# A change to a kernel

A Trainium2 kernel in raw Bass. Each change is traced through the code before it is run; then its result is given, and at the end why.

## The inputs

The reference program's inputs, by name, type and shape:

~~~text
L0_attn_x: float32 [8, 1024, 128]
L0_attn_Qw: float32 [128, 128]
L0_attn_Kw: float32 [128, 128]
L0_attn_Vw: float32 [128, 128]
L0_ffn_Wg: float32 [16, 128]
L0_ffn_bias_corr: float32 [16]
L0_ffn_W1: float32 [16, 64, 128]
L0_ffn_W2: float32 [16, 128, 64]
L0_ffn_Ws1: float32 [128, 128]
L0_ffn_Ws2: float32 [128, 128]
~~~

## The kernel

This version passes the check below. Parts that the changes do not touch are left out, as marked.

~~~python
from contextlib import ExitStack
import concourse.bass as bass
from concourse import mybir
F32 = mybir.dt.float32
F32R = mybir.dt.float32r
BF16 = mybir.dt.bfloat16
I32 = mybir.dt.int32
ALU = mybir.AluOpType
ACT = mybir.ActivationFunctionType
AX = mybir.AxisListType
P = 128
LN_EPS = 1e-5
# ... lines 13 to 21 left out
class FfnSems:
    def __init__(self, sem, tag):
# ... lines 24 to 28 left out
        self.xn2_done = sem(tag + "xn2_done")
        self.xnT_done = sem(tag + "xnT_done")
        self.xf_done = sem(tag + "xf_done")
        self.xhi_done = sem(tag + "xhi_done")
# ... lines 33 to 38 stand in the diff
        self.scw_done = sem(tag + "scw_done")
        self.scwT_done = sem(tag + "scwT_done")
        self.wT_done = sem(tag + "wT_done")
        self.w_stored = sem(tag + "w_stored")
# ... lines 43 to 51 left out
class AttentionSems:
    def __init__(self, sem):
# ... lines 54 to 62 left out
        self.qlo_done = sem("a_qlo_done")
        self.sc_done = sem("a_sc_done")
        self.max_done = sem("a_max_done")
        self.exp_done = sem("a_exp_done")
        self.tp_done = sem("a_tp_done")
        self.pT_done = sem("a_pT_done")
# ... lines 69 to 72 left out
        self.fin_done = sem("a_fin_done")
def macaron_kernel(nc, x, Qw, Kw, Vw, Wg, bias_corr, W1, W2, Ws1, Ws2, out):
    B, S, D = x.shape
    E, I, _ = W1.shape
    NT = B * S // P
    TG = 4
    GT = TG * P
    NG = NT // TG
    F = E * I + Ws1.shape[0]
    NCH = F // P
    NC = E * I // P
    QT = S // P
    EG = E // N_GRP
    UN = 2
    AHEAD = 4
# ... lines 88 to 90 left out
    PREP = 4
# ... lines 92 to 96 left out
    scratch = nc.dram_tensor("scratch", [2, NG, E, GT], F32, kind="Internal").ap()
    with ExitStack() as ctx:
        def sb(name, shape, dt=F32):
            return ctx.enter_context(nc.sbuf_tensor(name, shape, dt))
        def sem(name):
            return ctx.enter_context(nc.semaphore(name))
# ... lines 103 to 113 left out
        wgT = sb("wgT", [P, E])
# ... lines 115 to 135 left out
        x_f = sb("x_f", [P, UN, GT])
        x_hi = sb("x_hi", [P, UN, GT], F32R)
        x_lo = sb("x_lo", [P, UN, GT], F32R)
        scores = sb("scores", [P, UN, TG, E])
# ... lines 140 to 181 left out
        HQ = QT // 2
# ... lines 183 to 185 left out
        psum = ctx.enter_context(nc.psum_tensor("psum", [P, 8, 512], F32))
        up_ps = [psum[:, b, :] for b in range(HB)]
        o_ps = [psum[:, 3, :], psum[:, 4, :]]
        tr_ps = psum[:, 5, :]
        lg_ps = psum[:, 6, :]
        wT_ps = psum[:, 7, :]
        sc_ps = [psum[:, 0:2, :].rearrange("p a n -> p (a n)"), psum[:, 2:4, :].rearrange("p a n -> p (a n)")]
        tp_ps = psum[:, 4:6, :].rearrange("p a n -> p (a n)")
        misc_ps = psum[:, 6, :]
# ... lines 195 to 206 left out
        FF = [FfnSems(sem, "f0_"), FfnSems(sem, "f1_")]
        AT = AttentionSems(sem)
        def wait(eng, s, value):
            if not (isinstance(value, int) and value <= 0):
                eng.wait_ge(s, value)
        def nothing(step):
# ... lines 213 to 215 left out
        def _(sp):
# ... lines 217 to 221 left out
            sp.dma_start(bias_bc[:], bias_corr.rearrange("(a e) -> a e", a=1).broadcast_to([P, E])).then_inc(bias_in, 16)
# ... lines 223 to 228 left out
            def ffn(phase):
                F = FF[phase]
                def spread(n, u):
                    sp.wait_ge(F.wT_done, n + 1)
# ... lines 233 to 235 left out
                    if phase == 1 and isinstance(n, int) and n < UN:
                        if n == 0:
                            sp.wait_ge(FF[0].s_done, NG * NCH)
                        else:
                            sp.wait_ge(AT.u_done, 2 * B)
                    if not (isinstance(n, int) and n < 2):
                        sp.wait_ge(F.s_done, NCH * (n - 1) + 1)
                    for e in range(P // I):
                        src = scratch[phase, bass.ds(n, 1)].rearrange("n (c e) t -> (n e) c t", e=P // I)[e:e + 1]
                        sp.dma_start(wb[e * I:(e + 1) * I, u], src.broadcast_to([I, NC, GT])).then_inc(F.w_loaded, 16)
# ... lines 246 to 262 left out
            sp.wait_ge(stored, 16 * NG)
        @block.gpsimd
        def _(pool):
# ... lines 266 to 277 left out
            def inv_std(S_, n, var, out_, readers):
                pool.wait_ge(S_.var_done, n + 1)
                for r, count in readers:
                    wait(pool, r, count)
# ... lines 282 to 284 left out
            def ffn(F):
                def norm_root(g):
                    pool.wait_ge(F.wsum_done, g + 1)
                    wait(pool, F.scw_done, g)
# ... lines 289 to 314 left out
                def body(i, last):
                    for u in range(UN):
                        g = i * UN + u
                        for c in range(NCH):
                            j = u * NCH + c
                            if c == 0 and not last:
                                inv(g + PREP)
                            if c == 1 and not last:
                                norm_root(g + 2)
                            if c == 6 and not last:
                                x_lo_part(g + 2, u)
                            if last and F is FF[0] and j == 4:
                                attention_inv(0)
                            if not (last and j + AHEAD >= UN * NCH):
                                lo_part(i * (UN * NCH) + j + AHEAD, (j + AHEAD) % (UN * NCH))
# ... lines 330 to 339 left out
        def _(sc):
# ... lines 341 to 346 left out
            def normalise(F, g, t):
                if t == 0:
                    sc.wait_ge(F.shift_done, g + 1)
                    wait(sc, F.xnT_done, g)
                ins = nc.scalar.activation(xn[:, t, :], x_sb[:, bass.ds(g * TG + t, 1), :].rearrange("p t d -> p (t d)"),
                                           ACT.Identity, bias=shift[:, t:t + 1], scale=rstd[:, t:t + 1])
                if t == TG // 2 - 1:
                    ins.then_inc(F.xn_done, 1)
            def ffn(F, phase):
                def x_copy(g, u, src):
                    sc.wait_ge(F.xnT_done, g + 1)
                    wait(sc, F.xlo_done, g - 1)
                    wait(sc, F.lg_done, g - 1)
                    copy(x_f[:, u, :], src).then_inc(F.xf_done, 1)
                def x_hi_copy(g, u):
                    sc.wait_ge(F.xf_done, g + 1)
                    wait(sc, F.up_done, NCH * (g - 1))
# ... lines 364 to 374 stand in the diff
                    copy(wT[:], src[0:E, :]).then_inc(F.wT_done, 1)
                def oT_copy(g, u):
                    sc.wait_ge(F.down_done, NCH * (g + 1))
                    wait(sc, F.oTr_done, g)
                    copy(oT[:], o_ps[u]).then_inc(F.oT_copied, 1)
                def square(m, j):
                    sc.wait_ge(F.s_done, m + 1)
                    wait(sc, F.down_done, m + 1 - RING)
# ... lines 383 to 387 left out
                        normalise(F, n, t)
                def opening():
                    first_half(0)
# ... lines 391 to 403 stand in the diff
                    first_half(2)
# ... lines 405 to 427 stand in the diff
                    for u in range(UN):
                        g = i * UN + u
                        for c in range(NCH):
                            j = u * NCH + c
# ... lines 432 to 438 stand in the diff
                                x_hi_copy(g + 2, u)
                            if c == 7 and not last:
                                wT_copy(g + 2, wT_ps)
                            if c == 8 and not last:
                                x_copy(g + PREP, u, tr_ps)
# ... lines 444 to 454 stand in the diff
            def attention(close_ffn, start_ffn, lead_ffn):
                A = AT
                def z_hi_copy(b, u, half, src):
                    sc.wait_ge(A.t_done, 2 * b + half + 1)
                    copy(z_hi[:, u, half * 512:half * 512 + 512], src).then_inc(A.zhi_done, 1)
                def q_hi_copy(b, u, half, src):
                    sc.wait_ge(A.q_done, 2 * b + half + 1)
                    copy(q_hi[u][:, half * 512:half * 512 + 512], src).then_inc(A.qhi_done, 1)
                def uT_copy(b, half):
                    sc.wait_ge(A.u_done, 2 * b + half + 1)
                    wait(sc, A.out_done, 2 * (b - 1) + half + 1)
                    copy(uT[:, half, :], u_ps).then_inc(A.uT_done, 1)
                def exp(b, t, u):
                    m = QT * b + t
                    sc.wait_ge(A.max_done, m + 1)
                    wait(sc, A.tp_done, m + 1 - PR)
                    w = (t + 1) * P
                    nc.scalar.activation(prob[:, t % PR, 0:w], sc_ps[t % 2][:, 0:w], ACT.Exp, bias=nmax[:, u, t:t + 1],
                                         accum_out=rsum[:, u, t:t + 1]).then_inc(A.exp_done, 1)
                def pT_copy(b, t):
# ... lines 475 to 477 left out
                    if t % HQ == 0:
                        wait(sc, A.u_done, 2 * (b - 1) + half + 1)
                    copy(pT[half][:, 0:t + 1, q0:q0 + P],
                         tp_ps[:, 0:(t + 1) * P].rearrange("p (k q) -> p k q", q=P)).then_inc(A.pT_done, 1)
                def begin(k):
# ... lines 483 to 488 left out
                def body(i, first, last):
                    for u in range(UN):
                        b = i * UN + u
                        old = not (first and u == 0)
                        new = not (last and u == UN - 1)
                        for t in range(QT):
                            if t == 0 and not old:
                                close_ffn()
                            if t >= 2:
                                pT_copy(b, t - 2)
                            elif old:
                                pT_copy(b - 1, QT + t - 2)
                            if t == 7 and new:
                                q_hi_copy(b + 1, 1 - u, 0, misc_ps)
                            exp(b, t, u)
                            if t == 3:
                                q_hi_copy(b, u, 1, q_ps)
                            if t == 3 and old:
                                uT_copy(b - 1, 1)
                            if t == 0 and old:
                                uT_copy(b - 1, 0)
                            if t == 1 and old:
                                z_hi_copy(b, u, 1, z_ps)
                            if t == 5 and new:
                                z_hi_copy(b + 1, 1 - u, 0, misc_ps)
                            if last:
                                start_ffn(u * QT + t)
                def run():
                    body(0, True, False)
# ... lines 518 to 525 stand in the diff
                        lead_ffn(c)
                    uT_copy(B - 1, 1)
                    lead_ffn(AHEAD - 1)
                return begin, run
            def weights_hi(w):
                sc.wait_ge(wt_done, w + 1)
                src = wt_ps[w]
                flat = lambda a, k: a[:, 4 * k:4 * k + 4, :].rearrange("p c n -> p (c n)")
                if w < 2:
                    copy(flat(w1_hi, w), src).then_inc(wt_hi, 1)
                elif w < 4:
# ... lines 537 to 539 left out
                    copy(flat(w2_hi, w - 2), src).then_inc(wt_hi, 1)
                else:
                    copy(w1_hi[:, NC, :], src[:, 0:P])
                    copy(w2_hi[:, NC, :], src[:, P:2 * P])
                    copy(qkT[:].rearrange("p c n -> p (c n)"), src[:, 2 * P:4 * P]).then_inc(wt_hi, 1)
            def attention_matrix():
                copy(identb[:], ident[:]).then_inc(m_copied, 1)
                sc.wait_ge(m_done, 1)
                copy(m_f[:], wT_ps[:, 0:P], scale=float(D) ** -0.5).then_inc(m_copied, 1)
                sc.wait_ge(m_copied, 2)
                copy(m_hi[:], m_f[:]).then_inc(m_hi_done, 1)
            sc.wait_ge(const_done, 5)
            opening0, _, lead0, run0, close0 = ffn(FF[0], 0)
            _, start1, lead1, run1, close1 = ffn(FF[1], 1)
            opening0()
# ... lines 555 to 563 stand in the diff
            tt = nc.vector.tensor_tensor
            f32 = lambda ap: ap.bitcast(F32)
            v.wait_ge(const_done, 5)
            nc.vector.memset(cand[:, :, E:E + 4], ABSENT).then_inc(FF[0].stat, 1)
# ... lines 568 to 570 left out
            def weights_lo(w):
                v.wait_ge(wt_hi, w + 1)
                src = wt_ps[w]
                flat = lambda a, k: a[:, 4 * k:4 * k + 4, :].rearrange("p c n -> p (c n)")
                if w < 2:
                    tt(flat(w1_lo, w), src, f32(flat(w1_hi, w)), ALU.subtract).then_inc(wt_lo, 1)
                elif w < 4:
                    tt(flat(w2_lo, w - 2), src, f32(flat(w2_hi, w - 2)), ALU.subtract).then_inc(wt_lo, 1)
                else:
                    tt(w1_lo[:, NC, :], src[:, 0:P], f32(w1_hi[:, NC, :]), ALU.subtract)
                    tt(w2_lo[:, NC, :], src[:, P:2 * P], f32(w2_hi[:, NC, :]), ALU.subtract).then_inc(wt_lo, 1)
# ... lines 582 to 591 left out
            def norm_eps(S_, n, mv_, tiles, base):
                v.wait_ge(S_.stat, base + (n + 1) * (2 * tiles))
                nc.vector.tensor_scalar(mv_[:, 0:tiles, 1], mv_[:, 0:tiles, 1], LN_EPS, None, ALU.add).then_inc(S_.var_done, 1)
            def ffn(F, phase):
# ... lines 596 to 598 left out
                def norm_shift(g):
                    v.wait_ge(F.rstd_done, g + 1)
                    wait(v, F.xn_done, g)
                    wait(v, F.xn2_done, g)
# ... lines 603 to 606 left out
                def mean(g):
                    wait(v, F.shift_done, g)
                    norm_mean(F, g, bn, mv, TG, base)
                    norm_eps(F, g, mv, TG, base)
                def normalise(g, t):
                    v.wait_ge(F.shift_done, g + 1)
                    wait(v, F.xnT_done, g)
                    ins = nc.vector.tensor_scalar(xn[:, t, :], x_sb[:, bass.ds(g * TG + t, 1), :].rearrange("p t d -> p (t d)"),
                                                  rstd[:, t:t + 1], shift[:, t:t + 1], ALU.mult, ALU.add)
                    if t == TG - 1:
                        ins.then_inc(F.xn2_done, 1)
                def route(g, u, part):
                    done = [sum(STEPS[:part])]
                    score = scores[:, u]
                    def do(ins):
                        ins.then_inc(F.route, 1)
# ... lines 623 to 625 left out
                    def newton(part_):
                        if part_ == 0:
                            do(nc.vector.scalar_tensor_tensor(inv_u[:], inv[:], -0.5, score, ALU.mult, ALU.mult))
                        if part_ == 1:
                            do(tt(inv_w[:], inv_u[:], inv[:], ALU.mult))
                        if part_ == 2:
# ... lines 632 to 637 stand in the diff
                                                   ALU.mult, ALU.add))
                    if part == 1:
                        ch = choice[:].rearrange("p t (g e) -> p (t g) e", e=EG)
                        after(1)
# ... lines 642 to 703 left out
                    if part == 7:
# ... lines 705 to 708 left out
                        wait(v, F.scw_done, g)
                        do(nc.vector.scalar_tensor_tensor(chosen_root[:], marked[:, :, 0:E], PICKED, root[:], ALU.is_ge, ALU.mult))
                    if part == 8:
# ... lines 712 to 714 left out
                        nc.vector.tensor_scalar(wsum[:], wsum[:], ROUTE_EPS, 1.0 / ROUTE_SCALE,
                                                ALU.add, ALU.mult).then_inc(F.wsum_done, 1)
                    if part == 9:
                        v.wait_ge(F.norm_done, g + 1)
                        wait(v, F.scwT_done, g)
# ... lines 720 to 722 left out
                def gate(g, c, m, j, u):
# ... lines 724 to 726 left out
                    wait(v, F.sq_done, m + 1 - RING)
                    s_, h_ = s_sb[:, j % RING, :], up_ps[j % HB]
                    if c < NC:
                        ins = nc.vector.scalar_tensor_tensor(s_, h_, 0.0, wb[:, u, c, :], ALU.max, ALU.mult)
                    else:
                        ins = nc.vector.tensor_scalar(s_, h_, 0.0, None, ALU.max)
                    ins.then_inc(F.s_done, 1)
                def residual(g):
                    v.wait_ge(F.oTr_done, g + 1)
                    xs = x_sb[:, bass.ds(g * TG, TG), :].rearrange("p t d -> p (t d)")
                    nc.vector.scalar_tensor_tensor(xs, tr_ps, 0.5, xs, ALU.mult, ALU.add).then_inc(F.res_done, 1)
# ... lines 738 to 741 left out
                def route_parts(n, *parts):
                    for part in parts:
                        route(n, n % UN, part)
                def opening():
# ... lines 746 to 761 left out
                    route_parts(1, 0, 1)
# ... lines 763 to 765 left out
                    weights_lo(4)
                    route_parts(1, 2, 3, 4, 5, 6, 7, 8)
                    v.wait_ge(x_rest, 16)
                    stats(PREP, range(TG))
                    route_parts(1, 9)
                    v.wait_ge(m_hi_done, 1)
# ... lines 772 to 788 stand in the diff
                    start(17 + c)
                def body(i, first, last, extra):
                    for u in range(UN):
                        g = i * UN + u
                        for c in range(NCH):
                            j = u * NCH + c
                            m = i * (UN * NCH) + j
                            if j + AHEAD < UN * NCH:
                                gate(g + (c + AHEAD) // NCH, (c + AHEAD) % NCH, m + AHEAD, j + AHEAD, (j + AHEAD) // NCH)
                            elif not last:
                                gate(g + 1, (c + AHEAD) % NCH, m + AHEAD, (j + AHEAD) % (UN * NCH), 0)
                            if not last:
                                if c == 0:
                                    mean(g + PREP)
                                if c == 1:
                                    stats(g + PREP + 1, range(2))
                                if c == 3:
                                    stats(g + PREP + 1, range(2, TG))
                                    norm_shift(g + PREP)
                                if 3 <= c < 3 + TG // 2:
                                    normalise(g + PREP, c - 3 + TG // 2)
                                for part in ((7,), (8,), (), (), (9,), (), (), (), ())[c]:
                                    route(g + 2, u, part)
                                for part in ((), (), (), (0,), (1,), (2,), (3,), (4,), (5, 6))[c]:
                                    route(g + 3, 1 - u, part)
# ... lines 814 to 826 stand in the diff
            def attention(close_ffn, start_ffn, lead_ffn):
                A = AT
                def z_lo_part(b, u, half, src):
                    v.wait_ge(A.zhi_done, 2 * b + half + 1)
                    cs = slice(half * 512, half * 512 + 512)
                    tt(z_lo[:, u, cs], src, f32(z_hi[:, u, cs]), ALU.subtract).then_inc(A.zlo_done, 1)
                def q_lo_part(b, u, half, src):
                    v.wait_ge(A.qhi_done, 2 * b + half + 1)
                    cs = slice(half * 512, half * 512 + 512)
                    tt(q_lo[u][:, cs], src, f32(q_hi[u][:, cs]), ALU.subtract).then_inc(A.qlo_done, 1)
# ... lines 837 to 842 left out
                def mean(b):
                    wait(v, A.zn_done, 2 * b)
                    norm_mean(A, b, a_bn, a_mv, QT, 0)
                def normalise(b, u, half):
                    v.wait_ge(A.rstd_done, b + 1)
                    wait(v, A.u_done, 2 * (b - 1))
                    for t in range(half * HQ, (half + 1) * HQ):
                        ins = nc.vector.tensor_scalar(zn[:, u, t, :], x_sb[:, bass.ds(b * QT + t, 1), :].rearrange("p t d -> p (t d)"),
                                                      a_mv[:, t, 0:1], a_rstd[:, t:t + 1], ALU.subtract, ALU.mult)
                    ins.then_inc(A.zn_done, 1)
                def finish(b, u, half):
                    v.wait_ge(A.exp_done, QT * b + (half + 1) * HQ)
                    nc.vector.reciprocal(rinv[:, half, :], rsum[:, u, half * HQ:(half + 1) * HQ]).then_inc(A.rinv_done, 1)
                    v.wait_ge(A.out_done, 2 * b + half + 1)
                    v.wait_ge(A.rinv_done, 2 * b + half + 1)
                    for t in range(HQ):
                        xs = x_sb[:, bass.ds(b * QT + half * HQ + t, 1), :].rearrange("p t d -> p (t d)")
                        ins = nc.vector.scalar_tensor_tensor(xs, misc_ps[:, t * P:(t + 1) * P], rinv[:, half, t:t + 1], xs,
                                                             ALU.mult, ALU.add)
                    ins.then_inc(A.fin_done, 1)
                def begin(k):
# ... lines 864 to 882 left out
                def body(i, first, last):
                    for u in range(UN):
                        b = i * UN + u
                        old = not (first and u == 0)
                        new = not (last and u == UN - 1)
                        for t in range(QT):
                            if t == 5 and old:
                                finish(b - 1, 1 - u, 1)
                            row_max(b, t, u)
                            if t == 0 and not old:
                                close_ffn()
                                v.wait_ge(FF[0].res_done, NG)
                            if t < 2 and new:
                                stats(b + 1, t)
                            if t == 2 and old:
                                z_lo_part(b, u, 1, z_ps)
                                finish(b - 1, 1 - u, 0)
                            if t == 2 and new:
                                mean(b + 1)
                            if t == 3 and new:
                                norm_eps(A, b + 1, a_mv, QT, 0)
                            if t == 3:
                                q_lo_part(b, u, 1, q_ps)
                            if t == 3 and new:
                                normalise(b + 1, 1 - u, 0)
                            if t == 5 and new:
                                z_lo_part(b + 1, 1 - u, 0, misc_ps)
                                normalise(b + 1, 1 - u, 1)
                            if t == 7 and new:
                                q_lo_part(b + 1, 1 - u, 0, misc_ps)
                            if last:
                                start_ffn(u * QT + t)
                def run():
                    body(0, True, False)
                    with v.Fori(1, B // UN - 1) as i:
                        body(i, False, False)
                    body(B // UN - 1, False, True)
# ... lines 920 to 939 stand in the diff
            mm = nc.tensor.matmul
            def split3(out_, l_hi, l_lo, r_hi, r_lo, start=True, stop=True):
                mm(out_, l_hi, r_hi, start=start, stop=False)
                mm(out_, l_hi, r_lo, start=False, stop=False)
                return mm(out_, l_lo, r_hi, start=False, stop=stop)
            def weights_transpose(w):
                dst = wt_ps[w]
# ... lines 947 to 957 left out
                for c, src in enumerate(srcs):
                    ins = nc.tensor.transpose(dst[:, c * P:(c + 1) * P], src, ident[:])
                ins.then_inc(wt_done, 1)
            def attention_matrix():
                pe.wait_ge(wt_hi, N_SETS)
                pe.wait_ge(FF[0].wT_done, UN)
                mm(wT_ps[:, 0:P], qkT[:, 0, :], qkT[:, 1, :], start=True, stop=True).then_inc(m_done, 1)
            def ffn(F, phase):
                def xn_transpose(g, dst):
                    pe.wait_ge(F.xn_done, g + 1)
                    pe.wait_ge(F.xn2_done, g + 1)
# ... lines 969 to 979 stand in the diff
                    wait(pe, F.wT_done, g)
                    for t in range(TG):
                        ins = nc.tensor.transpose(dst[0:E, t * P:(t + 1) * P], scw[:, t, :], ident[:])
                    ins.then_inc(F.scwT_done, 1)
                def up(g, c, m, j, u):
                    if c == 0:
                        pe.wait_ge(F.xlo_done, g + 1)
                    wait(pe, F.s_done, m + 1 - HB)
                    split3(up_ps[j % HB], w1_hi[:, c, :], w1_lo[:, c, :], x_hi[:, u, :], x_lo[:, u, :]).then_inc(F.up_done, 1)
                def down(g, c, m, j, u):
                    if c == 0:
                        wait(pe, F.oT_copied, g - 1)
# ... lines 992 to 999 left out
                def o_transpose(g, copied):
                    pe.wait_ge(F.oT_copied, g + 1)
                    pe.wait_ge(F.xf_done, copied)
                    wait(pe, F.res_done, g)
                    for t in range(TG):
                        ins = nc.tensor.transpose(tr_ps[:, t * P:(t + 1) * P], oT[:, t * P:(t + 1) * P], ident[:])
                    ins.then_inc(F.oTr_done, 1)
                def opening():
                    pe.wait_ge(const_done, 2)
                    pe.wait_ge(wg_in, 16)
# ... lines 1010 to 1028 stand in the diff
                    attention_matrix()
                    pe.wait_ge(wt_hi, N_SETS)
# ... lines 1031 to 1046 stand in the diff
                    up(0, c, c, c, 0)
                def body(i, first, last, extra):
                    for u in range(UN):
                        g = i * UN + u
                        for c in range(NCH):
                            j = u * NCH + c
                            m = i * (UN * NCH) + j
                            if j + AHEAD < UN * NCH:
                                up(g + (c + AHEAD) // NCH, (c + AHEAD) % NCH, m + AHEAD, j + AHEAD, (j + AHEAD) // NCH)
# ... lines 1056 to 1062 stand in the diff
                                w_transpose(g + 2, wT_ps)
                            if c == 7 and not last:
                                wait(pe, F.xf_done, g + PREP)
                                wait(pe, F.res_done, g)
# ... lines 1067 to 1080 stand in the diff
            def attention(close_ffn, start_ffn, lead_ffn):
                A = AT
                N1 = FF[1]
                def z_transpose(b, u, half, dst):
                    pe.wait_ge(A.zn_done, 2 * b + half + 1)
                    for t in range(HQ):
                        ins = nc.tensor.transpose(dst[:, t * P:(t + 1) * P], zn[:, u, half * HQ + t, :], ident[:])
                    ins.then_inc(A.t_done, 1)
                def q_product(b, u, half, dst):
                    pe.wait_ge(A.zlo_done, 2 * b + half + 1)
                    cs = slice(half * 512, half * 512 + 512)
                    split3(dst, m_hi[:], m_lo[:], z_hi[:, u, cs], z_lo[:, u, cs]).then_inc(A.q_done, 1)
                def score(b, t, u):
                    if t % HQ == 0:
                        pe.wait_ge(A.qlo_done, 2 * b + t // HQ + 1)
                    wait(pe, A.exp_done, QT * b + t - 1)
                    dst = sc_ps[t % 2]
                    w = (t + 1) * P
                    qs = slice(t * P, (t + 1) * P)
                    for c0 in range(0, w, 512):
                        c1 = min(c0 + 512, w)
                        ins = split3(dst[:, c0:c1], q_hi[u][:, qs], q_lo[u][:, qs], z_hi[:, u, c0:c1], z_lo[:, u, c0:c1],
                                     stop=(c1 < w))
                    mm(dst[:, t * P:w], identb[:], maskb[:], start=False, stop=True).then_inc(A.sc_done, 1)
                def prob_transpose(b, t):
# ... lines 1106 to 1111 stand in the diff
                def mix(b, u, half, k0, k1):
                    last = (half + 1) * HQ
                    if k0 == 0:
                        pe.wait_ge(A.pT_done, QT * b + last)
                        wait(pe, A.uT_done, 2 * b + half)
                    for k in range(k0, k1):
                        q0 = max(0, k - half * HQ) * P
                        ins = mm(u_ps[:, q0:], zn[:, u, k, :], pT[half][:, k, q0:], start=(k == 0), stop=(k == last - 1))
                    if k1 == last:
# ... lines 1121 to 1133 stand in the diff
                def begin(k):
                    if k == 10:
                        z_transpose(0, 0, 0, misc_ps)
                    if k == 12:
                        z_transpose(0, 0, 1, u_ps)
                    if k == 15:
                        q_product(0, 0, 0, misc_ps)
                def body(i, first, last):
                    for u in range(UN):
# ... lines 1143 to 1145 left out
                        for t in range(QT):
# ... lines 1147 to 1153 left out
                            if t == 2 and not old:
                                pe.wait_ge(FF[0].res_done, NG)
# ... lines 1156 to 1159 left out
                            if t == 1 and old:
                                values(b - 1, 0)
                                pe.wait_ge(A.exp_done, QT * b)
                                z_transpose(b, u, 1, z_ps)
                            if t == 3:
                                pe.wait_ge(A.exp_done, QT * b + 1)
# ... lines 1166 to 1172 left out
                            if t == 5 and new:
                                wait(pe, A.fin_done, 2 * b)
                                z_transpose(b + 1, 1 - u, 0, misc_ps)
                            if t == 7:
                                mix(b, u, 0, 0, HQ)
                            if last:
                                start_ffn(u * QT + t)
                def run():
                    pe.wait_ge(m_ready, 1)
                    body(0, True, False)
                    with pe.Fori(1, B // UN - 1) as i:
                        body(i, False, False)
                    body(B // UN - 1, False, True)
# ... lines 1186 to 1210 stand in the diff
def kernel(**inputs):
    import numpy as _np
    import concourse.bacc as _bacc
    from concourse import mybir as _mybir
# ... lines 1215 to 1226 left out
~~~

## The check

Each version is built for the chip and then run in the instruction-level simulator with its race detector on. The run must end, and the outputs must be finite and agree with the reference within bounds. A version can fail by a data race, a semaphore race, a deadlock, NaN or inf, wrong values, a read of memory that it has not written, or a refusal by the build. The simulator fills memory that was never written with NaN and refuses most reads of bytes that still belong to an earlier tile.

## Change 1, to the kernel above

~~~diff
--- before.py
+++ after.py
@@ -33,6 +33,8 @@
         self.xlo_done = sem(tag + "xlo_done")
         self.lg_done = sem(tag + "lg_done")
         self.sig_done = sem(tag + "sig_done")
+        self.denom_done = sem(tag + "denom_done")
+        self.score_done = sem(tag + "score_done")
         self.route = sem(tag + "route")
         self.wsum_done = sem(tag + "wsum_done")
         self.norm_done = sem(tag + "norm_done")
@@ -364,11 +366,11 @@
                     if phase == 1 and isinstance(g, int) and g < UN:
                         sc.wait_ge(AT.sc_done, QT * (B - 1))
                     copy(x_hi[:, u, :], x_f[:, u, :]).then_inc(F.xhi_done, 1)
-                def sigmoid(g, u):
+                def sigmoid(g, u, src, by_exp=False):
                     sc.wait_ge(F.lg_done, g + 1)
                     wait(sc, F.wsum_done, g - 1)
-                    nc.scalar.activation(scores[:, u].rearrange("p t e -> p (t e)"), lg_ps[:, 0:TG * E],
-                                         ACT.Sigmoid).then_inc(F.sig_done, 1)
+                    nc.scalar.activation(scores[:, u].rearrange("p t e -> p (t e)"), src[:, 0:TG * E],
+                                         ACT.Exp if by_exp else ACT.Sigmoid, scale=-1.0 if by_exp else 1.0).then_inc(F.sig_done, 1)
                 def wT_copy(g, src):
                     sc.wait_ge(F.scwT_done, g + 1)
                     wait(sc, F.w_stored, 16 * g)
@@ -391,13 +393,13 @@
                     sc.wait_ge(wgT_done, 1)
                     copy(wgT[:], lg_ps[:, 0:E]).then_inc(wgT_copied, 1)
                     x_copy(0, 0, tr_ps)
-                    sigmoid(0, 0)
+                    sigmoid(0, 0, lg_ps)
                     first_half(1)
                     x_hi_copy(0, 0)
                     weights_hi(0)
                     weights_hi(1)
                     x_copy(1, 1, tr_ps)
-                    sigmoid(1, 1)
+                    sigmoid(1, 1, lg_ps)
                     weights_hi(2)
                     weights_hi(3)
                     x_hi_copy(1, 1)
@@ -405,23 +407,23 @@
                     x_copy(2, 0, tr_ps)
                     wT_copy(0, wT_ps)
                     weights_hi(4)
-                    sigmoid(2, 0)
+                    sigmoid(2, 0, lg_ps)
                     first_half(3)
                     x_copy(3, 1, tr_ps)
                     wT_copy(1, wT_ps)
                     attention_matrix()
                 def start(k):
                     for n in range(PREP):
-                        if k == (1, 5, 9, 12)[n]:
+                        if k == (1, 3, 9, 11)[n]:
                             first_half(n)
-                        if k == (2, 7, 10, 13)[n]:
-                            x_copy(n, n % UN, misc_ps)
-                        if n < 3 and k == (3, 8, 11)[n]:
-                            sigmoid(n, n % UN)
+                        if k == (2, 4, 10, 12)[n]:
+                            x_copy(n, n % UN, tr_ps)
+                        if n < 3 and k == (3, 5, 11)[n]:
+                            sigmoid(n, n % UN, tr_ps, by_exp=True)
                         if n < 2 and k == (8, 9)[n]:
                             x_hi_copy(n, n)
-                        if n < 2 and k == (14, 16)[n]:
-                            wT_copy(n, (misc_ps, wT_ps)[n])
+                        if n < 2 and k == (13, 16)[n]:
+                            wT_copy(n, (tr_ps, wT_ps)[n])
                 def lead(c):
                     square(c, c)
                 def body(i, first, last, extra):
@@ -432,7 +434,7 @@
                             if c == 0 and not (first and u == 0):
                                 oT_copy(g - 1, 1 - u)
                             if c == 3 and not last:
-                                sigmoid(g + 3, 1 - u)
+                                sigmoid(g + 3, 1 - u, lg_ps)
                             if 4 <= c < 4 + TG // 2 and not last:
                                 normalise(F, g + PREP, c - 4)
                             if c == 6 and not last:
@@ -444,11 +446,11 @@
                             if not (last and j + AHEAD >= UN * NCH):
                                 square(i * (UN * NCH) + j + AHEAD, (j + AHEAD) % (UN * NCH))
                             extra(j)
-                def run(extra):
-                    body(0, True, False, nothing)
+                def run(first_extra, last_extra):
+                    body(0, True, False, first_extra)
                     with sc.Fori(1, NG // UN - 1) as i:
                         body(i, False, False, nothing)
-                    body(NG // UN - 1, False, True, extra)
+                    body(NG // UN - 1, False, True, last_extra)
                 def close():
                     oT_copy(NG - 1, (NG - 1) % UN)
                 return opening, start, lead, run, close
@@ -518,8 +520,8 @@
                     with sc.Fori(1, B // UN - 1) as i:
                         body(i, False, False)
                     body(B // UN - 1, False, True)
+                    uT_copy(B - 1, 0)
                     pT_copy(B - 1, QT - 2)
-                    uT_copy(B - 1, 0)
                     pT_copy(B - 1, QT - 1)
                     start_ffn(16)
                     for c in range(AHEAD - 1):
@@ -555,9 +557,9 @@
             for c in range(AHEAD):
                 lead0(c)
             begin_attention, run_attention = attention(close0, start1, lead1)
-            run0(begin_attention)
+            run0(nothing, begin_attention)
             run_attention()
-            run1(nothing)
+            run1(nothing, nothing)
             close1()
         @block.vector
         def _(v):
@@ -632,6 +634,11 @@
                             do(nc.vector.scalar_tensor_tensor(inv[:], inv_w[:], 1.5, inv[:], ALU.add, ALU.mult))
                     if part == 0:
                         v.wait_ge(F.sig_done, g + 1)
+                        if phase == 1 and isinstance(g, int) and g < 3:
+                            nc.vector.tensor_scalar(score, score, 1.0, None, ALU.add).then_inc(F.denom_done, 1)
+                            v.wait_ge(F.denom_done, g + 1)
+                            nc.vector.reciprocal(score, score).then_inc(F.score_done, 1)
+                            v.wait_ge(F.score_done, g + 1)
                         wait(v, F.wsum_done, g)
                         do(tt(choice[:], score, bias_bc[:].unsqueeze(1).to_broadcast([P, TG, E]), ALU.add))
                         do(nc.vector.tensor_scalar(inv[:].bitcast(I32), score.bitcast(I32), -0.5, float(RSQRT_GUESS),
@@ -772,17 +779,17 @@
                     tt(m_lo[:], m_f[:], f32(m_hi[:]), ALU.subtract).then_inc(m_ready, 1)
                 def start(k):
                     for n in range(PREP + 1):
-                        if k == (0, 2, 8, 11, 15)[n]:
+                        if k == (0, 2, 8, 10, 14)[n]:
                             if n == 0:
                                 v.wait_ge(AT.fin_done, 2 * (B - 3))
                             stats(n, range(TG))
                             if n < PREP:
                                 mean(n)
-                        if n < PREP and k == (1, 3, 9, 12)[n]:
+                        if n < PREP and k == (1, 3, 9, 11)[n]:
                             second_half(n)
-                    for n, slots in ((0, {5: (0, 1), 6: (2, 3), 7: (4, 5), 8: (6,), 9: (7, 8), 11: (9,)}),
-                                     (1, {10: (0, 1), 11: (2, 3), 12: (4,), 13: (5, 6), 14: (7, 8), 16: (9,)}),
-                                     (2, {17: (0, 1), 18: (2, 3), 19: (4, 5), 20: (6,)})):
+                    for n, slots in ((0, {4: (0, 1), 5: (2,), 6: (3,), 7: (4, 5), 8: (6,), 9: (7, 8), 10: (9,)}),
+                                     (1, {10: (0, 1), 11: (2, 3), 12: (4, 5), 13: (6,), 14: (7, 8), 15: (9,)}),
+                                     (2, {15: (0, 1), 16: (2, 3), 17: (4, 5), 18: (6,)})):
                         route_parts(n, *slots.get(k, ()))
                 def lead(c):
                     gate(0, c, c, c, 0)
@@ -814,13 +821,13 @@
                             if c == 2 and not (first and u == 0):
                                 residual(g - 1)
                             extra(j)
-                def run(extra):
+                def run(first_extra, last_extra):
+                    body(0, True, False, first_extra)
                     if phase == 1:
                         v.wait_ge(AT.fin_done, 2 * B)
-                    body(0, True, False, nothing)
                     with v.Fori(1, NG // UN - 1) as i:
                         body(i, False, False, nothing)
-                    body(NG // UN - 1, False, True, extra)
+                    body(NG // UN - 1, False, True, last_extra)
                 def close():
                     residual(NG - 1)
                 return opening, start, lead, run, close
@@ -920,20 +927,21 @@
                     b, u = B - 1, (B - 1) % UN
                     start_ffn(16)
                     finish(b, u, 0)
-                    for c in range(AHEAD - 1):
+                    for c in range(AHEAD):
                         lead_ffn(c)
-                    finish(b, u, 1)
-                    lead_ffn(AHEAD - 1)
-                return begin, run
+                def end(k):
+                    if k == 0:
+                        finish(B - 1, (B - 1) % UN, 1)
+                return begin, run, end
             opening0, _, lead0, run0, close0 = ffn(FF[0], 0)
             _, start1, lead1, run1, close1 = ffn(FF[1], 1)
             opening0()
             for c in range(AHEAD):
                 lead0(c)
-            begin_attention, run_attention = attention(close0, start1, lead1)
-            run0(begin_attention)
+            begin_attention, run_attention, end_attention = attention(close0, start1, lead1)
+            run0(nothing, begin_attention)
             run_attention()
-            run1(nothing)
+            run1(end_attention, nothing)
             close1()
         @block.tensor
         def _(pe):
@@ -969,11 +977,11 @@
                     for t in range(TG):
                         ins = nc.tensor.transpose(dst[:, t * P:(t + 1) * P], xn[:, t, :], ident[:])
                     ins.then_inc(F.xnT_done, 1)
-                def logits(g, u):
+                def logits(g, u, dst):
                     pe.wait_ge(F.xf_done, g + 1)
                     wait(pe, F.sig_done, g)
                     for t in range(TG):
-                        ins = mm(lg_ps[:, t * E:(t + 1) * E], x_f[:, u, t * P:(t + 1) * P], wgT[:], start=True, stop=True)
+                        ins = mm(dst[:, t * E:(t + 1) * E], x_f[:, u, t * P:(t + 1) * P], wgT[:], start=True, stop=True)
                     ins.then_inc(F.lg_done, 1)
                 def w_transpose(g, dst):
                     pe.wait_ge(F.scw_done, g + 1)
@@ -1010,19 +1018,19 @@
                     nc.tensor.transpose(lg_ps[:, 0:E], wg_raw[:], ident[0:E, 0:E]).then_inc(wgT_done, 1)
                     xn_transpose(0, tr_ps)
                     pe.wait_ge(wgT_copied, 1)
-                    logits(0, 0)
+                    logits(0, 0, lg_ps)
                     weights_transpose(0)
                     weights_transpose(1)
                     pe.wait_ge(F.xf_done, 1)
                     xn_transpose(1, tr_ps)
-                    logits(1, 1)
+                    logits(1, 1, lg_ps)
                     weights_transpose(2)
                     weights_transpose(3)
                     pe.wait_ge(F.xf_done, 2)
                     xn_transpose(2, tr_ps)
                     weights_transpose(4)
                     w_transpose(0, wT_ps)
-                    logits(2, 0)
+                    logits(2, 0, lg_ps)
                     pe.wait_ge(F.xf_done, 3)
                     xn_transpose(3, tr_ps)
                     w_transpose(1, wT_ps)
@@ -1031,16 +1039,14 @@
                     pe.wait_ge(wt_lo, N_SETS)
                 def start(k):
                     for n in range(PREP):
-                        if k == (2, 7, 10, 13)[n]:
-                            wait(pe, F.sig_done, n if n < 3 else 0)
-                            pe.wait_ge(*((AT.fin_done, 2 * (B - 3) + 1), (AT.qlo_done, 2 * (B - 1) + 1),
-                                         (AT.fin_done, 2 * (B - 2) + 1), (AT.fin_done, 2 * (B - 1)))[n])
-                            xn_transpose(n, misc_ps)
-                        if n < 3 and k == (3, 8, 11)[n]:
-                            logits(n, n % UN)
-                    if k == 14:
+                        if k == (2, 4, 10, 12)[n]:
+                            pe.wait_ge(*((AT.pT_done, QT * (B - 2)), (F.sig_done, 1), (AT.pT_done, QT * (B - 1)), (F.sig_done, 3))[n])
+                            xn_transpose(n, tr_ps)
+                        if n < 3 and k == (3, 5, 11)[n]:
+                            logits(n, n % UN, tr_ps)
+                    if k == 13:
                         pe.wait_ge(F.xf_done, PREP)
-                        w_transpose(0, misc_ps)
+                        w_transpose(0, tr_ps)
                     if k == 16:
                         w_transpose(1, wT_ps)
                 def lead(c):
@@ -1056,7 +1062,7 @@
                             elif not last:
                                 up(g + 1, (c + AHEAD) % NCH, m + AHEAD, (j + AHEAD) % (UN * NCH), 0)
                             if c == 2 and not last:
-                                logits(g + 3, 1 - u)
+                                logits(g + 3, 1 - u, lg_ps)
                             if c == 2 and not (first and u == 0):
                                 o_transpose(g - 1, NG + 2 if last else g + PREP)
                             if c == 6 and not last:
@@ -1067,14 +1073,13 @@
                                 xn_transpose(g + PREP, tr_ps)
                             down(g, c, m, j, u)
                             extra(j)
-                def run(extra):
+                def run(first_extra, last_extra):
                     if phase == 1:
                         pe.wait_ge(AT.pT_done, QT * B)
-                        pe.wait_ge(AT.fin_done, 2 * B)
-                    body(0, True, False, nothing)
+                    body(0, True, False, first_extra)
                     with pe.Fori(1, NG // UN - 1) as i:
                         body(i, False, False, nothing)
-                    body(NG // UN - 1, False, True, extra)
+                    body(NG // UN - 1, False, True, last_extra)
                 def close():
                     o_transpose(NG - 1, NG + 2)
                 return opening, start, lead, run, close
@@ -1106,6 +1111,8 @@
                     m = QT * b + t
                     pe.wait_ge(A.exp_done, m + 1)
                     wait(pe, A.pT_done, m)
+                    if t == HQ and isinstance(b, int) and b >= B - 2:
+                        pe.wait_ge(*((N1.sig_done, 2), (N1.wT_done, 1))[b - (B - 2)])
                     for k in range(t + 1):
                         ins = nc.tensor.transpose(tp_ps[:, k * P:(k + 1) * P], prob[:, t % PR, k * P:(k + 1) * P], ident[:])
                     ins.then_inc(A.tp_done, 1)
@@ -1121,13 +1128,10 @@
                         ins.then_inc(A.u_done, 1)
                 def values(b, half):
                     pe.wait_ge(A.uT_done, 2 * b + half + 1)
-                    if isinstance(b, int) and (b, half) in ((B - 3, 1), (B - 2, 0), (B - 2, 1), (B - 1, 0)):
-                        pe.wait_ge(*{(B - 3, 1): (N1.sig_done, 1), (B - 2, 0): (N1.sig_done, 2), (B - 2, 1): (N1.sig_done, 3),
-                                     (B - 1, 0): (N1.wT_done, 1)}[b, half])
-                    elif half == 0:
+                    if half == 0 and not (isinstance(b, int) and b == B - 1):
                         pe.wait_ge(A.qlo_done, 2 * b + 3)
                     else:
-                        pe.wait_ge(A.fin_done, 2 * b + 1)
+                        pe.wait_ge(A.fin_done, 2 * b + half)
                     for t in range(HQ):
                         ins = mm(misc_ps[:, t * P:(t + 1) * P], uT[:, half, t * P:(t + 1) * P], vw[:], start=True, stop=True)
                     ins.then_inc(A.out_done, 1)
@@ -1186,25 +1190,30 @@
                     b, u = B - 1, (B - 1) % UN
                     prob_transpose(b, QT - 2)
                     values(b, 0)
+                    pe.wait_ge(A.exp_done, QT * B)
+                    lead_ffn(0)
                     prob_transpose(b, QT - 1)
                     start_ffn(16)
-                    pe.wait_ge(A.exp_done, QT * B)
-                    for c in range(AHEAD - 1):
+                    for c in range(1, AHEAD - 1):
                         lead_ffn(c)
                     pe.wait_ge(N1.wT_done, UN)
                     mix(b, u, 1, 0, QT)
-                    values(b, 1)
                     lead_ffn(AHEAD - 1)
-                return begin, run
+                def end(k):
+                    if k == 0:
+                        values(B - 1, 1)
+                    if k == 1:
+                        pe.wait_ge(A.fin_done, 2 * B)
+                return begin, run, end
             opening0, _, lead0, run0, close0 = ffn(FF[0], 0)
             _, start1, lead1, run1, close1 = ffn(FF[1], 1)
             opening0()
             for c in range(AHEAD):
                 lead0(c)
-            begin_attention, run_attention = attention(close0, start1, lead1)
-            run0(begin_attention)
+            begin_attention, run_attention, end_attention = attention(close0, start1, lead1)
+            run0(nothing, begin_attention)
             run_attention()
-            run1(nothing)
+            run1(end_attention, nothing)
             close1()
 _INS = ["L0_attn_x", "L0_attn_Qw", "L0_attn_Kw", "L0_attn_Vw", "L0_ffn_Wg", "L0_ffn_bias_corr", "L0_ffn_W1", "L0_ffn_W2",
         "L0_ffn_Ws1", "L0_ffn_Ws2"]
~~~

### Trace

1. Hunks in order.
- Two semaphores per phase, `denom_done` and `score_done`.
- ACT `sigmoid` gains `src` and `by_exp` (Exp, scale -1); the opening passes `lg_ps`.
- ACT `start`: slots move, and the PSUM source changes from `misc_ps` to `tr_ps` (bank 5).
- `run` takes two extras on ACT, DVE and PE. The ACT tail puts `uT_copy(B-1,0)` first.
- DVE route part 0 adds 1 and takes the reciprocal for phase 1, g<3. DVE `start` slots move. Its wait on `fin_done` 2B goes after the first body, and `finish(B-1,1)` becomes `end(0)`.
- PE: `logits` takes `dst`, `start` uses `tr_ps`, `prob_transpose` gets a wait at t==HQ, and the waits in `values` change. `lead_ffn(0)` moves up, and `values(B-1,1)` and the `fin_done` wait go into `end`.

2. Slot geometry. `tp_ps` is banks 4 and 5 and `tr_ps` is bank 5. A transpose for t writes (t+1)*128 columns, so t=0..3 stays in bank 4 and t=4..7 reaches bank 5. With QT=8 and HQ=4, ACT runs `pT_copy(b,t-2)` at slot t. The PE tail issues `prob_transpose(b,QT-2)` and then QT-1. So the body ends at t=5 in slot 7, that is `prob_transpose(b,t-2)` at slot t.

3. Can the new users of bank 5 meet a prob transpose? At k=2 (b=B-2) PE waits for `pT_done` QT*(B-2), so every copy through batch B-3 is finished.
- Then `xn_transpose(0)`, `x_copy(0)` (xf 1), `logits(0)` waiting xf 1, Exp (sig 1).
- k=4 waits sig 1, and `logits(1)` at k=5 waits xf 2.
- `prob_transpose(B-2,4)` in slot 6 waits `sig_done` 2. That comes from ACT k=5, which follows PE's own `logits(1)` at k=5, so PE does not block itself.

4. Second batch. k=10 waits `pT_done` QT*(B-1), and ACT makes the last of those copies in slot 9. `logits(2)` at k=11 gives sig 3, and k=12 waits sig 3. `w_transpose(0,tr_ps)` at k=13 waits xf 4 (ACT k=12) and `scw_done` 1 (DVE part 9 at k=10). `prob_transpose(B-1,4)` in slot 14 waits `wT_done` 1 from ACT k=13. All reads of bank 5 are closed on both sides. The tuple index `b-(B-2)` is 0 or 1.

5. Bank 6 now belongs to attention until the FFN body. `values(B-2,0)` waits qlo 2(B-2)+3, the last misc read by `q_lo_part(B-1)` half 0. `values(B-2,1)` waits fin 2(B-2)+1. `values(B-1,0)` waits fin 2(B-1), that is `finish(B-2,1)`. `values(B-1,1)` waits fin 2B-1, `finish(B-1,0)`. Each matches the previous reader. `z_transpose(b+1)` keeps its wait on fin 2b.

6. Does `logits(3,1,lg_ps)` in the first FFN body land on misc data still being read? `extra(j)` closes each step: j=0 issues `values(B-1,1)`, j=1 waits `fin_done` 2B, and the logits are issued at j=2. The order is held by the semaphore.

7. Deadlock around that point. PE j=0: `up(4)` waits s_done 2, `down(0)`, then `values` waits `uT_done` 2B. ACT supplies it between lead 2 and lead 3. Square 2 needs gate 2, which needs `up(2)`, issued before the mix. DVE j=0: gate 4, mean(4), route(2,7), then `finish` waiting out_done 2B. PE j=1 waits fin 2B after `up(5)`, which needs only s_done 3. No cycle.

8. Tail. PE: `prob_transpose(6)`, `values(B-1,0)` needing uT_done 2B-1. ACT does that copy first, from `mix(b,u,0,0,HQ)` of slot 7. Then exp_done QT*B permits `up(0)` into bank 0, a score bank whose exps are all done. `prob_transpose(7)` follows. `w_transpose(1,wT_ps)` still follows `values(B-1,0)`, so the half 0 u data has been copied if it shares bank 7. `up(3)` waits s_done 1. DVE gate 3 no longer waits on `finish` half 1. Nothing printed aliases `s_sb` with `prob`; the allocations are left out.

9. Exp path. exp(-x), plus 1, then reciprocal equals the sigmoid. DVE waits on `denom_done` g+1 between the two and `score_done` g+1 before readers, for g=0,1,2 in turn. The Trainium skill's Vector engine page says DRAIN does not make a same-engine read-after-write safe; these semaphores do. The body routes g=3 and above part 0 with true Sigmoid from ACT, so the two forms agree in coverage: by_exp for n<3, real from `g+3`.

10. Route slots. Part 9 of group 0 is at k=10 before group 1 parts 0,1 in the same call. Group 1 part 9 is at k=15 before group 2 parts 0,1. Every part 0..9 appears once for groups 0 and 1, and 0..6 for group 2; the body starts at 7. `wsum_done` 1 is at k=9 and 2 at k=14, ahead of the waits in part 0 at k=10 and k=15. `start(17+c)` reaches 17 and 18. sig 1, 2, 3 come at ACT 3, 5, 11, before DVE 4, 10, 15.

11. Normalisation slots. ACT `first_half(1)` at k=3 needs shift 2 from DVE `second_half(1)` at k=3, and both wait for xnT 1 from PE k=2. For n=3: mean at 10, halves at 11, copy at 12, with xnT 3 at PE k=10. `x_copy(3)` needs xlo 2, from `x_hi_copy(1)` at k=9. The Pool order is left out; the relative order of mean(3), wsum 1 and part 9 on DVE is as before.

12. The moved DVE wait. Body 0 has `stats(5)` and `stats(6)`, reading groups 5 and 6, batches 2 and 3 at two groups each. The wait in slot 0 covers batches up to B-4, enough for B of 7 or more. `finish(B-1,1)` writes the last group, and the wait for fin 2B stands before the loop that reaches it. For a small B this would be open.

13. Forecast: the riskiest new access is bank 5 shared between the FFN preparation and prob transposes, closed by `pe.wait_ge(*((N1.sig_done, 2), (N1.wT_done, 1))[b - (B - 2)])`. What stays open is hidden aliasing. No printed line leads to a failure, so a pass is expected.

Verdict before the run: it passes the check (chance of passing: 80 in 100).

### Result

The version deadlocked.

~~~text
DeadlockException: Deadlock detected!
simulate(): machine quiescent with 58 timeline(s) still parked — deadlock:
  core 0 I-2277: parked on SemWait { wait: SyncWait { sync_type: semaphore, id: 136, ant_name: Some("f0_route"), wait_mode: sem_ge_imm, wait_value: Some(92), wait_reg: None }, receive_overhead_ns: 7 }
  core 0 I-306: parked on SemWait { wait: SyncWait { sync_type: semaphore, id: 146, ant_name: Some("f0_sq_done"), wait_mode: sem_ge_imm, wait_value: Some(2), wait_reg: None }, receive_overhead_ns: 35 }
[cut]
~~~

## Trying a fix

I-2277 waits for `f0_route` to reach 92 and I-306 for `f0_sq_done` to reach 2; the rest of the message is cut. Both belong to phase 0. The vector `lead(c)` calls `start(17 + c)` in both phases, and phase 0 never calls `start` for slots 0 to 16. Before the change, slots 17 to 20 gave group 2 its parts 0 to 6. The new dictionary `{15: (0, 1), 16: (2, 3), 17: (4, 5), 18: (6,)}` leaves phase 0 only parts 4 to 6. Route counts include the missing parts 0 to 3, so the wait is likely the one in part 4. It blocks the vector engine after gate 0; without gate 1 there is no square 1, hence `f0_sq_done` stays below 2. Step 10 counted slots for phase 1 only. Phase 0 needs its four-slot schedule back inside `lead`; the earlier phase 1 slots can stay. The tensor and scalar `lead` call no `start`.

~~~diff
--- before.py
+++ after.py
@@ -794,5 +794,8 @@
                 def lead(c):
                     gate(0, c, c, c, 0)
-                    start(17 + c)
+                    if phase == 0:
+                        route_parts(2, *((0, 1), (2, 3), (4, 5), (6,))[c])
+                    else:
+                        start(17 + c)
                 def body(i, first, last, extra):
                     for u in range(UN):
~~~

Phase 0 again issues parts 0 to 6 of group 2, once each and in the order of the passing kernel, so its route count is whole when the body starts at part 7. Phase 1 keeps slots 15 to 18, with 17 and 18 still reached through `lead`. The patch adds no semaphore and no space. The remaining risk is a second fault in phase 1 that the early stop hid, such as an alias in left-out allocations met by the earlier `lead_ffn(0)`. Chance of passing: 79 in 100.

The patched version passed the check.

The pass confirms that phase 0 lacked parts 0 to 3 of group 2, and that phase 1 runs with its new slots; it was not run on a chip. The patch cures the fault, adds no wait and gives up nothing of the change in phase 1. The end of the vector `opening`, which phase 1 never runs, is another place for the missing parts. That the stuck wait stands in part 4 rests on left-out lines, as the cause's "likely" says.

## Why change 1 failed

The rule that decides the case comes from the code: a wait for a count needs that many increments issued by some program, and `done = [sum(STEPS[:part])]` takes all earlier parts of the group as issued. Before the change, group 2's four slots were exactly 17 to 20, the ones that `lead(c)` reaches in both phases, so the shared table was whole for each. A chip would hang too: the Trainium skill's page on debugging hangs names unsatisfiable semaphore waits as a cause.

The trace in hindsight. Step 10 went wrong: "Every part 0..9 appears once for groups 0 and 1, and 0..6 for group 2". That count holds only for FF[1], whose `start1` also runs slots 0 to 16. The step named `start(17+c)` but did not ask which other caller reaches it.

The printed lines showed the second caller. `opening0, _, lead0, run0, close0` discards phase 0's `start`, `lead0(c)` runs four times before `run0`, and the printed part of `opening` routes only group 1. Step 13 repeated the miss with "No printed line leads to a failure".

Step 12 left a doubt about B. The patched version keeps that moved wait and passed, so the doubt is not the fault here. Of the other steps, the waits that steps 3 to 5 quote recount correctly for attention and phase 1, but they say nothing of phase 0.

To carry over. When a slot table inside a shared function is shifted, list which slots each caller really reaches and count the parts for every caller, here phase 0 with only 17 to 20 against phase 1 with all of them.
